# A change to a kernel

A Trainium2 kernel in raw Bass. Each change is traced through the code before it is run; then its result is given, and at the end why.

## The inputs

From the reference program:

~~~python
kernel_name = 'mk_seq_postln_d1_jaxref_r8_7f67aa'
~~~

The reference program's inputs, by name, type and shape:

~~~text
L0_attn_X: float32 [1, 1024, 256]
L0_attn_W_in: float32 [768, 256]
L0_attn_b_in: float32 [768]
L0_attn_W_out: float32 [256, 256]
L0_attn_b_out: float32 [256]
L0_ffn_gate_w: float32 [256, 8]
L0_ffn_fc1_w: float32 [8, 256, 256]
L0_ffn_fc1_b: float32 [8, 256]
L0_ffn_fc2_w: float32 [8, 256, 256]
L0_ffn_fc2_b: float32 [8, 256]
L0_ffn_alpha: float32 [8]
~~~

## The kernel

This version passes the check below. Parts that the changes do not touch are left out, as marked.

~~~python
from contextlib import ExitStack
import numpy as np
import concourse.bass as bass
from concourse import mybir
ALU = mybir.AluOpType
ACT = mybir.ActivationFunctionType
AX_X = mybir.AxisListType.X
F32 = mybir.dt.float32
F32R = mybir.dt.float32r
P = 128
ROPE_THETA = 10000.0
# ... lines 12 to 19 stand in the diff
    E = expert_w.shape[0]
    ROT = 2 * rope_tok.shape[-1]
    HALF = rope_tok.shape[-1]
    NH = S // 512
    TPH = T // NH
    assert (D, KD, NH, E, T) == (256, 2, 2, 8, 8)
    with ExitStack() as ctx:
        def sb(name, shape, dt=F32):
            return ctx.enter_context(nc.sbuf_tensor(name, shape, dt))
        def sem(name):
            return ctx.enter_context(nc.semaphore(name))
        ps = ctx.enter_context(nc.psum_tensor("ps", [P, 8, 512], F32))
        xT = sb("xT", [P, KD, S])
# ... lines 33 to 50 stand in the diff
        wkv_lo = sb("wkv_lo", [P, KD, 2 * D], F32R)
        wq_hi = sb("wq_hi", [P, KD, D + ROT], F32R)
        wq_lo = sb("wq_lo", [P, KD, D + ROT], F32R)
        kv = sb("kv", [P, T, 2 * D])
        ksq = sb("ksq", [P, T])
# ... lines 56 to 61 left out
        qa = sb("qa", [P, NH, 512])
        qb = sb("qb", [P, NH, 512])
        qT = sb("qT", [P, KD, S])
        gT_hi = sb("gT_hi", [P, KD, S], F32R)
        gT_lo = sb("gT_lo", [P, KD, S], F32R)
        z = sb("z", [P, T, D])
        acc = sb("acc", [P, T, D])
        x1 = sb("x1", [P, T, D])
        rot_a, rot_b = (x1[:, i * T // 2:(i + 1) * T // 2, :].rearrange("p t (u r) -> p (t u) r", r=ROT)
                        for i in range(2))
        stats = sb("stats", [P, T, 6])
# ... lines 73 to 78 stand in the diff
        gpad = sb("gpad", [P, KD, P], F32R)
        lgT = sb("lgT", [2 * E, S])
        lgp = sb("lgp", [P, T, 2 * E])
        lg = sb("lg", [P, T, E])
        lg2 = sb("lg2", [P, T, E])
# ... lines 84 to 86 left out
        which = sb("which", [P, 2, T])
# ... lines 88 to 90 left out
        comb = sb("comb", [P, T, E])
        comb_p = sb("comb_p", [P, T, 2 * E])
        combT = sb("combT", [2 * E, S], F32R)
        b2_hi = sb("b2_hi", [2 * E, D], F32R)
        b2_lo = sb("b2_lo", [2 * E, D], F32R)
# ... lines 96 to 141 stand in the diff
                for slot in range(2):
                    sp.wait_ge(w2_ok, pair * 2 + (slot - 1))
                    sp.dma_start(wraw[:, slot, :], expert_w[bass.ds(pair * 2 + slot, 1)].squeeze(0))\
                      .then_inc(l_exp[slot], 16)
            for j in range(T // 2):
                sp.wait_ge(out_ok, 2 * j + 2)
                sp.dma_start(out[2 * j * P:(2 * j + 2) * P, :].rearrange("(t p) d -> p t d", p=P),
                             z[:, 2 * j:2 * j + 2, :]).then_inc(stored, 16)
            sp.wait_ge(stored, 16 * (T // 2))
        @block.gpsimd
        def _(pool):
            g = nc.gpsimd
            g.memset(ident[:], 0.0).then_inc(ident0, 1)
            g.memset(zero[:], 0.0).then_inc(const_ok, 1)
            g.memset(eps[:], LN_EPS).then_inc(const_ok, 1)
            g.memset(raw(gpad[:]), 0.0).then_inc(gpad0, 1)
            pool.wait_ge(ident0, 1)
# ... lines 159 to 193 stand in the diff
                cols = slice(part * 2 * D, (part + 1) * 2 * D)
                src = wraw[:, slot, cols]
                g.tensor_tensor(w_hi[:, slot, cols], src, zero[:].to_broadcast([P, 2 * D]),
                                ALU.add).then_inc(w_part, 1)
                pool.wait_ge(w_part, n_parts)
                g.tensor_tensor(w_lo[:, slot, cols], src, raw(w_hi[:, slot, cols]), ALU.subtract).then_inc(ok, 1)
            pool.wait_ge(const_ok, 1)
            for e in range(2):
                pool.wait_ge(l_exp[e], 16)
                split(e, 0, 2 * e + 1, w1_ok)
                split(e, 1, 2 * e + 2, w2_ok)
            with pool.Fori(1, E // 2) as pair:
# ... lines 206 to 249 stand in the diff
                             bias=eps[:]).then_inc(sd_ok, 1)
            def x1_high(t):
                act.wait_ge(x1T_mm, t + 1)
# ... lines 253 to 282 stand in the diff
            gelu(0, 1, 1, b1[:, 0, :])
            act.wait_ge(gap_ok, 1)
            a.activation(th[:], gap[:], ACT.Tanh, scale=0.5).then_inc(th_ok, 1)
            for n in range(NH):
                for m in range(KD):
                    gelu(1, n, m, b1[:, 1, :])
            for c in range(2):
                act.wait_ge(combT_mm, c + 1)
                a.copy(combT[:, half(c)], ps[0:2 * E, 6 + c, :]).then_inc(combT_ok, 1)
            with act.Fori(1, E // 2) as pair:
                e0 = pair * 2
                a.copy(b1_now[:], b1[:, bass.ds(e0, 2), :]).then_inc(b1_ok, 1)
                act.wait_ge(b1_ok, pair)
                for slot in range(2):
                    for n in range(NH):
                        for m in range(KD):
                            gelu(e0 + slot, n, m, b1_now[:, slot, :])
            for j in range(T // 2):
# ... lines 301 to 319 stand in the diff
                dve.wait_ge(knorm_ok, n + 1)
# ... lines 321 to 348 stand in the diff
                                       in1=rT[:, 0, half(n)], op0=ALU.add, op1=ALU.mult).then_inc(qab_ok, 1)
# ... lines 350 to 362 stand in the diff
            dve.wait_ge(acol_ok, 1)
            for k in range(KD):
                v.tensor_scalar(wo_hi[:, k, :], wout[:, k, :], acol[:, k:k + 1], None,
                                ALU.mult).then_inc(wo_hi_ok, 1)
            for k in range(KD):
                dve.wait_ge(wo_hi_ok, k + 1)
# ... lines 369 to 396 stand in the diff
                                raw(fT_hi[:, :, tile(t)]), ALU.subtract).then_inc(x1_lo_ok, 1)
# ... lines 398 to 413 stand in the diff
                i = 2 * n + m
                dve.wait_ge(g_hi_ok, e * 4 + (i + 1))
                v.tensor_tensor(gT_lo[:, m, half(n)], h[:, i, :], raw(gT_hi[:, m, half(n)]),
                                ALU.subtract).then_inc(g_lo_ok, 1)
            def combine(e, n, first=False):
                for j in (2 * n, 2 * n + 1):
                    dve.wait_ge(y_mm, e * 4 + (j + 1))
                    if not first:
                        dve.wait_ge(y_ok, e * 4 + (j - 3))
                    for t in (2 * j, 2 * j + 1):
                        w = comb[:, t, e:e + 1] if isinstance(e, int) else comb[:, t, bass.ds(e, 1)]
                        last = v.scalar_tensor_tensor(
                            out=acc[:, t, :], in0=ps[:, 4 + j, (t % 2) * D:(t % 2 + 1) * D], scalar=w,
                            in1=(x1 if first else acc)[:, t, :], op0=ALU.mult, op1=ALU.add)
                    last.then_inc(y_ok, 1)
            g_low(0, 0, 0)
            g_low(0, 0, 1)
            g_low(0, 1, 0)
            steps = [0]
            def step(ins):
                steps[0] += 1
                ins.then_inc(route, 1)
# ... lines 436 to 442 stand in the diff
                step(v.reduce_max(top[:, k, :], src[:], axis=AX_X))
                step(v.tensor_tensor(hit[:], src[:], per_tile(top[:, k, :]), ALU.is_equal))
                step(v.tensor_tensor(hit[:], hit[:], order_b, ALU.mult))
                step(v.reduce_max(which[:, k, :], hit[:], axis=AX_X))
                step(v.tensor_tensor(sel[:, k, :, :], order_b, per_tile(which[:, k, :]), ALU.is_equal))
            largest(0, lg)
            step(v.scalar_tensor_tensor(out=lg2[:], in0=sel[:, 0, :, :], scalar=MASKED, in1=lg[:],
                                        op0=ALU.mult, op1=ALU.add))
            largest(1, lg2)
            v.tensor_tensor(gap[:], top[:, 0, :], top[:, 1, :], ALU.subtract).then_inc(gap_ok, 1)
            g_low(0, 1, 1)
            dve.wait_ge(th_ok, 1)
            v.tensor_scalar(wt[:, 0, :], th[:], 0.5, 0.5, ALU.mult, ALU.add)
            step(v.tensor_scalar(wt[:, 1, :], th[:], -0.5, 0.5, ALU.mult, ALU.add))
# ... lines 457 to 463 stand in the diff
            combine(0, 0, first=True)
            for m in range(KD):
                g_low(1, 0, m)
            combine(0, 1, first=True)
            for m in range(KD):
                g_low(1, 1, m)
            combine(1, 0)
            for i, j in enumerate((2, 3, 0, 1)):
                dve.wait_ge(bias_mm, i + 1)
                dve.wait_ge(y_ok, 4 + j + 1 if j < 2 else j + 1)
                for t in (2 * j, 2 * j + 1):
                    last = v.tensor_tensor(acc[:, t, :], ps[:, 4 + j, (t % 2) * D:(t % 2 + 1) * D],
                                           acc[:, t, :], ALU.add)
                last.then_inc(bias_ok, 1)
            dve.wait_ge(bias_ok, 4)
            with dve.Fori(1, E // 2) as pair:
                e0 = pair * 2
                for slot in range(2):
                    for m in range(KD):
                        g_low(e0 + slot, 0, m)
                    combine(e0 + (slot - 1), 1)
                    for m in range(KD):
                        g_low(e0 + slot, 1, m)
                    combine(e0 + slot, 0)
            def last_stats(j):
                dve.wait_ge(y_ok, 4 * (E - 1) + j + 1)
                for t in (2 * j, 2 * j + 1):
                    v.bn_stats(stats[:, t, :], acc[:, t, :]).then_inc(stats2_ok, 1)
# ... lines 492 to 514 stand in the diff
                for k, (lh, ll, rh, rl) in enumerate(terms):
                    nc.tensor.matmul(dst, lh, rh, start=k == 0, stop=False)
# ... lines 517 to 530 stand in the diff
                        pe.wait_ge(kv_ok, 4 + bank + 1)
                    product(ps[:, bank, :], [(wq_hi[:, k, tile(m)], wq_lo[:, k, tile(m)],
                                              fT_hi[:, k, half(n)], fT_lo[:, k, half(n)]) for k in range(KD)])\
                        .then_inc(q_mm, 1)
            pe.wait_ge(wq_lo_ok, 1)
            q_half(0)
            pe.wait_ge(kv_ok, T)
            for t in range(T):
                pe.wait_ge(kv_prod, t + 1)
                pe.wait_ge(krec_ok, t // TPH + 1)
                for k in range(KD):
                    last = nc.tensor.matmul(ps[:, 2 + k, 0:1], z[:, t, tile(k)], krec[:, t:t + 1],
                                            start=t == 0, stop=t == T - 1)
            last.then_inc(a_mm, 1)
# ... lines 545 to 551 stand in the diff
                    pe.wait_ge(z_ok, t - 3)
                product(ps[:, 4 + t % 4, 0:D], [(gT_hi[:, k, tile(t)], gT_lo[:, k, tile(t)],
                                                 wo_hi[:, k, :], wo_lo[:, k, :]) for k in range(KD)])\
                    .then_inc(o_mm, 1)
            def x1_transpose(t):
                pe.wait_ge(x1_ok, t + 1)
                if t >= 2:
                    pe.wait_ge(x1_lo_ok, t - 1)
                for k in range(KD):
                    last = nc.tensor.transpose(ps[:, 2 + t % 2, tile(k)], x1[:, t, tile(k)], ident[:])
                last.then_inc(x1T_mm, 1)
            def fc1(e, slot, n):
                for m in range(KD):
                    if not isinstance(e, int) or e > 0:
                        pe.wait_ge(h_ok, e * 4 + (2 * n + m - 3))
                    product(ps[:, 2 * n + m, :],
# ... lines 568 to 574 stand in the diff
                    if not isinstance(e, int) or e > 0:
                        pe.wait_ge(y_ok, e * 4 + (j - 3))
                    for t in (2 * j, 2 * j + 1):
                        last = product(ps[:, 4 + j, (t % 2) * D:(t % 2 + 1) * D],
                                       [(gT_hi[:, k, tile(t)], gT_lo[:, k, tile(t)],
# ... lines 580 to 593 stand in the diff
                for k in range(KD):
                    nc.tensor.matmul(ps[:, 4 + n, :], gpad[:, k, :], fT_hi[:, k, half(n)], start=k == 0, stop=False)
                    last = nc.tensor.matmul(ps[:, 4 + n, :], gpad[:, k, :], fT_lo[:, k, half(n)],
                                            start=False, stop=k == KD - 1)
                last.then_inc(lg_mm, 1)
            fc1(0, 0, 1)
            pe.wait_ge(lgT_ok, 2)
            for t in range(T):
                last = nc.tensor.transpose(ps[:, 6, t * 2 * E:(t + 1) * 2 * E], lgT[:, tile(t)],
                                           ident[0:2 * E, 0:2 * E])
# ... lines 604 to 611 stand in the diff
            pe.wait_ge(comb_p_ok, 1)
            pe.wait_ge(y_ok, 4)
            for t in range(T):
                last = nc.tensor.transpose(ps[0:2 * E, 6 + t // 4, tile(t % 4)], comb_p[:, t, :], ident[:])
                if t % 4 == 3:
                    last.then_inc(combT_mm, 1)
            pe.wait_ge(w2_ok, 2)
# ... lines 619 to 621 left out
            for j in (2, 3, 0, 1):
                if j < 2:
                    pe.wait_ge(y_ok, 4 + j + 1)
                for t in (2 * j, 2 * j + 1):
                    dst = ps[:, 4 + j, (t % 2) * D:(t % 2 + 1) * D]
                    nc.tensor.matmul(dst, combT[:, tile(t)], b2_hi[:], start=True, stop=False)
                    last = nc.tensor.matmul(dst, combT[:, tile(t)], b2_lo[:], start=False, stop=True)
                last.then_inc(bias_mm, 1)
            with pe.Fori(1, E // 2) as pair:
                e0 = pair * 2
                for slot in range(2):
                    pe.wait_ge(w1_ok, e0 + (slot + 1))
# ... lines 634 to 637 left out
                    pe.wait_ge(w2_ok, e0 + (slot + 1))
                    fc2(e0 + slot, slot, 0)
            fc2(E - 1, 1, 1)
def kernel(**inputs):
# ... lines 642 to 645 left out
    S, D = x.shape
    T, KD, ROT = S // P, D // P, D // 2
    def blocks(m):
        return m.reshape(-1, P, m.shape[-1]).transpose(1, 0, 2)
    w_in, b_in = a["attn_W_in"], a["attn_b_in"]
    swap = np.arange(ROT) ^ 1
    w_q = np.concatenate([w_in[:D], w_in[:ROT][swap]])
    b_q = np.concatenate([b_in[:D], b_in[:ROT][swap]]).reshape(-1, P).T
    inv_freq = (np.float32(1.0) / np.float32(ROPE_THETA) ** (np.arange(0, ROT, 2, dtype=np.float32)
                                                             / np.float32(ROT))).astype(np.float32)
    angle = np.arange(S, dtype=np.float32)[:, None] * inv_freq[None, :]
    cos, sin = np.cos(angle), np.sin(angle)
    rope_tok = np.stack([t.reshape(T, P, ROT // 2).transpose(1, 0, 2) for t in (cos, sin)], axis=1)
    sign = np.where(np.arange(ROT) % 2 == 0, -1.0, 1.0).astype(np.float32)
    rope_t = np.stack([np.repeat(cos, 2, axis=1).T, np.repeat(sin, 2, axis=1).T * sign[:, None]], axis=1)
# ... lines 661 to 683 stand in the diff
    for name, value in arrays.items():
        value = np.ascontiguousarray(value)
        send[f"in_{name}"] = value
        args.append(nc.dram_tensor(f"in_{name}", value.shape, F32, kind="ExternalInput").ap())
    out = nc.dram_tensor("out", (S, D), F32, kind="ExternalOutput")
    layer_kernel(nc, *args, out.ap())
    result = run_bass_kernel_spmd(nc, [send], core_ids=[0])
    return result.results[0]["out"].reshape(1, S, D)
~~~

## The check

Each version is built for the chip and then run in the instruction-level simulator with its race detector on. The run must end, and the outputs must be finite and agree with the reference within bounds. A version can fail by a data race, a semaphore race, a deadlock, NaN or inf, wrong values, a read of memory that it has not written, or a refusal by the build. The simulator fills memory that was never written with NaN and refuses most reads of bytes that still belong to an earlier tile.

## Change 1, to the kernel above

~~~diff
--- before.py
+++ after.py
@@ -12,8 +12,9 @@
 LN_EPS = 1e-5
 NORM_FLOOR = 1e-12
 MASKED = -3.0e38
-def layer_kernel(nc, x_tok, x_t, w_kv_t, w_q_t, w_out_t, b_kv, b_q, b_out, rope_tok, rope_t,
-                 gate_w, expert_w, fc1_b, fc2_b, alpha, tie_order, out):
+WARM_LOADS = 16
+def layer_kernel(nc, x_tok, x_t, w_kv_t, w_q_t, w_out_t, b_rows, rope_tok, rope_t,
+                 columns, expert_w, fc2_b, out):
     _, T, D = x_tok.shape
     S = T * P
     KD = D // P
@@ -33,18 +34,19 @@
         wkv = sb("wkv", [P, KD, 2 * D])
         wq = sb("wq", [P, KD, D + ROT])
         wout = sb("wout", [P, KD, D])
-        bkv = sb("bkv", [P, 2 * D])
-        bq = sb("bq", [P, 3])
-        bout = sb("bout", [P, D])
+        brow = sb("brow", [P, 3 * D])
+        bkv, bout = brow[:, 0:2 * D], brow[:, 2 * D:3 * D]
         rtok = sb("rtok", [P, 2, T, HALF])
         rT = sb("rT", [P, 2, S])
-        gw = sb("gw", [P, KD, E])
         wraw = sb("wraw", [P, 2, 4 * D])
-        b1 = sb("b1", [P, E, KD])
+        cols = sb("cols", [P, columns.shape[1]])
+        bq = cols[:, 0:3]
+        gw = cols[:, 3:3 + KD * E].rearrange("p (k e) -> p k e", k=KD)
+        b1 = cols[:, 3 + KD * E:3 + 2 * KD * E].rearrange("p (e k) -> p e k", k=KD)
+        alp = cols[:, 3 + 2 * KD * E:3 + 2 * KD * E + E]
+        order = cols[:, 3 + 2 * KD * E + E:3 + 2 * KD * E + 2 * E]
         b1_now = sb("b1_now", [P, 2, KD])
         b2 = sb("b2", [2 * E, D])
-        alp = sb("alp", [P, E])
-        order = sb("order", [P, E])
         fT_hi = sb("fT_hi", [P, KD, S], F32R)
         fT_lo = sb("fT_lo", [P, KD, S], F32R)
         wkv_hi = sb("wkv_hi", [P, KD, 2 * D], F32R)
@@ -73,6 +75,7 @@
         mv = sb("mv", [P, T, 2])
         sd = sb("sd", [P, T])
         rstd = sb("rstd", [P, T])
+        shift = sb("shift", [P, T])
         ident = sb("ident", [P, P])
         eps = sb("eps", [P, 1])
         zero = sb("zero", [P, 1])
@@ -96,46 +99,68 @@
         w_hi = sb("w_hi", [P, 2, 4 * D], F32R)
         w_lo = sb("w_lo", [P, 2, 4 * D], F32R)
         h = kv[:, 0:2 * NH, :]
-        l_wkv, l_wq, l_wout, l_bkv, l_bq, l_bout, l_rtok, l_rT, l_small, l_x = (
-            sem(f"l_{n}") for n in "wkv wq wout bkv bq bout rtok rT small x".split())
+        l_wq, l_wout, l_brow, l_rtok, l_rT, l_cols, l_b2, l_x = (
+            sem(f"l_{n}") for n in "wq wout brow rtok rT cols b2 x".split())
+        l_wkv = [sem(f"l_wkv{k}") for k in range(KD)]
         l_xT = [sem(f"l_xT{c}") for c in range(4)]
         l_exp = [sem(f"l_exp{slot}") for slot in range(2)]
         stored = sem("stored")
         wkv_hi_ok, wkv_lo_ok, xT_hi_ok, xT_lo_ok, wq_hi_ok, wq_lo_ok = (
             sem(n) for n in "wkv_hi_ok wkv_lo_ok xT_hi_ok xT_lo_ok wq_hi_ok wq_lo_ok".split())
-        kv_mm, kv_ok, rot_parts, rot_ok, kv_prod, ksq_ok, knorm_ok, kfloor_ok, krec_ok = (
-            sem(n) for n in "kv_mm kv_ok rot_parts rot_ok kv_prod ksq_ok knorm_ok kfloor_ok krec_ok".split())
+        kv_mm, kv_ok, rot_parts, rot_ok, vrot_parts, vrot_ok, kv_prod, ksq_ok, knorm_ok, kfloor_ok, krec_ok = (
+            sem(n) for n in "kv_mm kv_ok rot_parts rot_ok vrot_parts vrot_ok kv_prod ksq_ok knorm_ok kfloor_ok krec_ok".split())
         q_mm, qab_ok, q_rot_ok, q_pass_ok, q_hi_ok, q_lo_ok = (
             sem(n) for n in "q_mm qab_ok q_rot_ok q_pass_ok q_hi_ok q_lo_ok".split())
         a_mm, acol_ok, wo_hi_ok, wo_lo_ok = (sem(n) for n in "a_mm acol_ok wo_hi_ok wo_lo_ok".split())
-        o_mm, res_dbl, res_ok, z_ok, stats_ok, mv_ok, sd_ok, rstd_ok, x1_ok, x1T_mm, x1_hi_ok, x1_lo_ok = (
-            sem(n) for n in "o_mm res_dbl res_ok z_ok stats_ok mv_ok sd_ok rstd_ok x1_ok x1T_mm x1_hi_ok x1_lo_ok".split())
+        o_mm, res_dbl, res_ok, z_ok, stats_ok, mv_ok, sd_ok, rstd_ok, shift_ok, x1_ok, x1T_mm, x1_hi_ok, x1_lo_ok = (
+            sem(n) for n in "o_mm res_dbl res_ok z_ok stats_ok mv_ok sd_ok rstd_ok shift_ok x1_ok x1T_mm x1_hi_ok x1_lo_ok".split())
         ident0, ident_ok, gpad0, gate_hi_ok, gate_ok, b2_hi_ok, b2_ok = (
             sem(n) for n in "ident0 ident_ok gpad0 gate_hi_ok gate_ok b2_hi_ok b2_ok".split())
         lg_mm, lgT_ok, lgp_mm, lgp_ok, route, gap_ok, th_ok, comb_p_ok, combT_mm, combT_ok, bias_mm, bias_ok = (
             sem(n) for n in "lg_mm lgT_ok lgp_mm lgp_ok route gap_ok th_ok comb_p_ok combT_mm combT_ok bias_mm bias_ok".split())
-        const_ok, b1_ok, w_part, w1_ok, w2_ok, fc1_mm, h_ok, g_hi_ok, g_lo_ok, y_mm, y_ok = (
-            sem(n) for n in "const_ok b1_ok w_part w1_ok w2_ok fc1_mm h_ok g_hi_ok g_lo_ok y_mm y_ok".split())
-        stats2_ok, mv2_ok, sd2_ok, rstd2_ok, out_ok = (
-            sem(n) for n in "stats2_ok mv2_ok sd2_ok rstd2_ok out_ok".split())
+        const_ok, b1_ok, w_part, w1_ok, w2_ok, h_ok, g_hi_ok, g_lo_ok, y_mm, y_ok = (
+            sem(n) for n in "const_ok b1_ok w_part w1_ok w2_ok h_ok g_hi_ok g_lo_ok y_mm y_ok".split())
+        fc1_mm = [sem(f"fc1_mm{n}") for n in range(NH)]
+        stats2_ok, mv2_ok, sd2_ok, rstd2_ok, shift2_ok, out_ok = (
+            sem(n) for n in "stats2_ok mv2_ok sd2_ok rstd2_ok shift2_ok out_ok".split())
         def raw(part):
             return part.bitcast(F32)
         def half(n):
             return slice(n * 512, (n + 1) * 512)
         def tile(t):
             return slice(t * P, (t + 1) * P)
+        POOL_ROTATES = ((0, 2), (2, 3), (4, 6), (6, 7))
+        DVE_ROTATES = (3, 7)
+        def pairs(ap):
+            return ap.rearrange("p t (i c) -> p t i c", c=2)
+        def rotary_product(t0, t1, part, c):
+            tiles = slice(t0, t1)
+            return (pairs((rot_a, rot_b)[part][:, tiles, :])[:, :, :, c],
+                    pairs(kv[:, tiles, 0:ROT])[:, :, :, c if part == 0 else 1 - c], rtok[:, part, tiles, :])
+        def rotary_sum(t0, t1, c):
+            tiles = slice(t0, t1)
+            return (pairs(kv[:, tiles, 0:ROT])[:, :, :, c], pairs(rot_a[:, tiles, :])[:, :, :, c],
+                    pairs(rot_b[:, tiles, :])[:, :, :, c])
         block = ctx.enter_context(nc.Block())
         @block.sync
         def _(sp):
-            sp.dma_start(wkv[:], w_kv_t).then_inc(l_wkv, 16)
-            for c in range(4):
-                cols = slice(c * 256, (c + 1) * 256)
-                sp.dma_start(xT[:, :, cols], x_t[:, :, cols]).then_inc(l_xT[c], 16)
+            def load_x_t(c):
+                part = slice(c * 256, (c + 1) * 256)
+                sp.dma_start(xT[:, :, part], x_t[:, :, part]).then_inc(l_xT[c], 16)
+            sp.dma_start(wkv[:, 0, :], w_kv_t[:, 0, :]).then_inc(l_wkv[0], 16)
+            load_x_t(0)
+            sp.dma_start(wkv[:, 1, :], w_kv_t[:, 1, :]).then_inc(l_wkv[1], 16)
+            load_x_t(1)
+            sp.dma_start(brow[:], b_rows.partition_broadcast(P)).then_inc(l_brow, 16)
+            load_x_t(2)
+            load_x_t(3)
             sp.dma_start(rtok[:], rope_tok).then_inc(l_rtok, 16)
             sp.dma_start(wq[:], w_q_t).then_inc(l_wq, 16)
+            sp.dma_start(acc[:], x_tok).then_inc(l_x, 16)
+            sp.dma_start(cols[:], columns).then_inc(l_cols, 16)
             sp.dma_start(rT[:], rope_t).then_inc(l_rT, 16)
             sp.dma_start(wout[:], w_out_t).then_inc(l_wout, 16)
-            sp.dma_start(acc[:], x_tok).then_inc(l_x, 16)
+            sp.dma_start(b2[:], fc2_b).then_inc(l_b2, 16)
             for e in range(2):
                 sp.dma_start(wraw[:, e, :], expert_w[e]).then_inc(l_exp[e], 16)
             with sp.Fori(1, E // 2) as pair:
@@ -159,35 +184,28 @@
             g.affine_select(out=ident[:], in_=ident[:], compare_op=ALU.not_equal, fill=1.0, base=0,
                             pattern=[[-1, P]], channel_multiplier=1).then_inc(ident_ok, 1)
             pool.wait_ge(l_rtok, 16)
-            for j in range(T // 2):
-                two = slice(2 * j, 2 * j + 2)
-                k_pair = kv[:, two, 0:ROT].rearrange("p t (i c) -> p t i c", c=2)
-                a_pair = rot_a[:, two, :].rearrange("p t (i c) -> p t i c", c=2)
-                b_pair = rot_b[:, two, :].rearrange("p t (i c) -> p t i c", c=2)
-                pool.wait_ge(kv_ok, 2 * j + 2)
+            for i, (t0, t1) in enumerate(POOL_ROTATES):
+                pool.wait_ge(kv_ok, t1)
                 for c in range(2):
-                    g.tensor_tensor(a_pair[:, :, :, c], k_pair[:, :, :, c], rtok[:, 0, two, :], ALU.mult)
-                    g.tensor_tensor(b_pair[:, :, :, c], k_pair[:, :, :, 1 - c], rtok[:, 1, two, :],
-                                    ALU.mult).then_inc(rot_parts, 1)
-                pool.wait_ge(rot_parts, 2 * j + 2)
-                g.tensor_tensor(k_pair[:, :, :, 0], a_pair[:, :, :, 0], b_pair[:, :, :, 0], ALU.subtract)
-                g.tensor_tensor(k_pair[:, :, :, 1], a_pair[:, :, :, 1], b_pair[:, :, :, 1],
-                                ALU.add).then_inc(rot_ok, 1)
-            pool.wait_ge(l_x, 16)
-            g.tensor_tensor(acc[:], acc[:], acc[:], ALU.add).then_inc(res_dbl, 1)
-            pool.wait_ge(l_bout, 16)
-            pool.wait_ge(res_dbl, 1)
-            g.tensor_tensor(acc[:], acc[:], bout[:].unsqueeze(1).to_broadcast([P, T, D]),
-                            ALU.add).then_inc(res_ok, 1)
+                    g.tensor_tensor(*rotary_product(t0, t1, 0, c), ALU.mult)
+                    g.tensor_tensor(*rotary_product(t0, t1, 1, c), ALU.mult).then_inc(rot_parts, 1)
+                pool.wait_ge(rot_parts, 2 * i + 2)
+                pool.wait_ge(ksq_ok, t1)
+                g.tensor_tensor(*rotary_sum(t0, t1, 0), ALU.subtract)
+                g.tensor_tensor(*rotary_sum(t0, t1, 1), ALU.add).then_inc(rot_ok, 1)
+            pool.wait_ge(l_brow, 16)
             for n in range(NH):
-                pool.wait_ge(qab_ok, 2 * n + 2)
-                g.tensor_tensor(qT[:, 0, half(n)], qa[:, n, :], qb[:, n, :], ALU.add).then_inc(q_rot_ok, 1)
-            pool.wait_ge(l_small, 5 * 16)
+                pool.wait_ge(res_dbl, n + 1)
+                four = slice(n * TPH, (n + 1) * TPH)
+                g.tensor_tensor(acc[:, four, :], acc[:, four, :], bout.unsqueeze(1).to_broadcast([P, TPH, D]),
+                                ALU.add).then_inc(res_ok, 1)
+            pool.wait_ge(l_cols, 16)
             pool.wait_ge(gpad0, 1)
-            g.tensor_copy(gpad[:, :, 0:E], gw[:]).then_inc(gate_hi_ok, 1)
+            g.tensor_copy(gpad[:, :, 0:E], gw).then_inc(gate_hi_ok, 1)
+            pool.wait_ge(l_b2, 16)
             g.tensor_copy(b2_hi[:], b2[:]).then_inc(b2_hi_ok, 1)
             pool.wait_ge(gate_hi_ok, 1)
-            g.tensor_tensor(gpad[:, :, E:2 * E], gw[:], raw(gpad[:, :, 0:E]), ALU.subtract).then_inc(gate_ok, 1)
+            g.tensor_tensor(gpad[:, :, E:2 * E], gw, raw(gpad[:, :, 0:E]), ALU.subtract).then_inc(gate_ok, 1)
             pool.wait_ge(b2_hi_ok, 1)
             g.tensor_tensor(b2_lo[:], b2[:], raw(b2_hi[:]), ALU.subtract).then_inc(b2_ok, 1)
             def split(slot, part, n_parts, ok):
@@ -206,44 +224,47 @@
                 e0 = pair * 2
                 for slot in range(2):
                     pool.wait_ge(l_exp[slot], pair * 16 + 16)
-                    pool.wait_ge(fc1_mm, e0 * 4 + (4 * slot - 4))
+                    pool.wait_ge(fc1_mm[1], e0 * 2 + (2 * slot - 2))
                     split(slot, 0, e0 * 2 + (2 * slot + 1), w1_ok)
                     pool.wait_ge(y_mm, e0 * 4 + (4 * slot - 4))
                     split(slot, 1, e0 * 2 + (2 * slot + 2), w2_ok)
         @block.scalar
         def _(act):
             a = nc.scalar
-            act.dma_start(bkv[:], b_kv.partition_broadcast(P)).then_inc(l_bkv, 16)
-            act.dma_start(bq[:], b_q).then_inc(l_bq, 16)
-            act.dma_start(bout[:], b_out.partition_broadcast(P)).then_inc(l_bout, 16)
-            act.dma_start(gw[:], gate_w).then_inc(l_small, 16)
-            act.dma_start(b1[:], fc1_b).then_inc(l_small, 16)
-            act.dma_start(b2[:], fc2_b).then_inc(l_small, 16)
-            act.dma_start(alp[:], alpha.partition_broadcast(P)).then_inc(l_small, 16)
-            act.dma_start(order[:], tie_order.partition_broadcast(P)).then_inc(l_small, 16)
-            act.wait_ge(l_wkv, 16)
-            a.copy(wkv_hi[:], wkv[:]).then_inc(wkv_hi_ok, 1)
-            for c in range(4):
-                cols = slice(c * 256, (c + 1) * 256)
+            def x_high(c):
+                part = slice(c * 256, (c + 1) * 256)
                 act.wait_ge(l_xT[c], 16)
-                a.copy(fT_hi[:, :, cols], xT[:, :, cols]).then_inc(xT_hi_ok, 1)
+                a.copy(fT_hi[:, :, part], xT[:, :, part]).then_inc(xT_hi_ok, 1)
+            for k in range(KD):
+                act.wait_ge(l_wkv[k], 16)
+                a.copy(wkv_hi[:, k, :], wkv[:, k, :]).then_inc(wkv_hi_ok, 1)
+                x_high(k)
+            x_high(2)
+            x_high(3)
             act.wait_ge(l_wq, 16)
             a.copy(wq_hi[:], wq[:]).then_inc(wq_hi_ok, 1)
             for t in range(T):
-                act.wait_ge(rot_ok, t // 2 + 1)
-                a.activation(gT_lo[:, t // TPH, (t % TPH) * D:(t % TPH + 1) * D], kv[:, t, 0:D], ACT.Square, accum_out=ksq[:, t:t + 1]).then_inc(ksq_ok, 1)
+                act.wait_ge(kv_ok, t + 1)
+                a.activation(gT_lo[:, t // TPH, (t % TPH) * D:(t % TPH + 1) * D], kv[:, t, 0:D], ACT.Square,
+                             accum_out=ksq[:, t:t + 1]).then_inc(ksq_ok, 1)
                 if t % TPH == TPH - 1:
                     act.wait_ge(ksq_ok, t + 1)
                     q4 = slice(t - TPH + 1, t + 1)
                     a.activation(knorm[:, q4], ksq[:, q4], ACT.Sqrt).then_inc(knorm_ok, 1)
-            act.wait_ge(l_bq, 16)
+                if t in (3, 5):
+                    if t == 3:
+                        act.wait_ge(l_x, 16)
+                    four = slice((t - 3) // 2 * TPH, ((t - 3) // 2 + 1) * TPH)
+                    a.mul(acc[:, four, :], acc[:, four, :], 2.0).then_inc(res_dbl, 1)
+            act.wait_ge(l_cols, 16)
             for n in range(NH):
                 act.wait_ge(q_mm, 3 * n + 3)
                 a.activation(qT[:, 1, half(n)], ps[:, (6, 1)[n], :], ACT.Identity,
                              bias=bq[:, 1:2]).then_inc(q_pass_ok, 1)
+                act.wait_ge(q_rot_ok, n + 1)
+                a.copy(gT_hi[:, 0, half(n)], qT[:, 0, half(n)]).then_inc(q_hi_ok, 1)
                 act.wait_ge(q_pass_ok, n + 1)
-                act.wait_ge(q_rot_ok, n + 1)
-                a.copy(gT_hi[:, :, half(n)], qT[:, :, half(n)]).then_inc(q_hi_ok, 1)
+                a.copy(gT_hi[:, 1, half(n)], qT[:, 1, half(n)]).then_inc(q_hi_ok, 1)
             def root(j):
                 act.wait_ge(mv_ok, 2 * j + 2)
                 a.activation(sd[:, 2 * j:2 * j + 2], mv[:, 2 * j:2 * j + 2, 1], ACT.Sqrt,
@@ -253,30 +274,35 @@
                 a.copy(fT_hi[:, :, tile(t)], ps[:, 2 + t % 2, 0:D].rearrange("p (k c) -> p k c", k=KD))\
                  .then_inc(x1_hi_ok, 1)
             act.wait_ge(const_ok, 2)
+            def normalise(j, src, dst, shifts, done):
+                act.wait_ge(shifts, j + 1)
+                for t in (2 * j, 2 * j + 1):
+                    a.activation(dst[:, t, :], src[:, t, :], ACT.Identity, scale=rstd[:, t:t + 1],
+                                 bias=shift[:, t:t + 1]).then_inc(done, 1)
             root(0)
-            root(1)
-            x1_high(0)
-            x1_high(1)
-            root(2)
-            x1_high(2)
-            x1_high(3)
-            root(3)
-            for t in range(4, T):
-                x1_high(t)
+            normalise(0, z, x1, shift_ok, x1_ok)
+            for j in range(1, T // 2):
+                root(j)
+                x1_high(2 * j - 2)
+                x1_high(2 * j - 1)
+                normalise(j, z, x1, shift_ok, x1_ok)
             def gelu(e, n, m, bias):
                 i = 2 * n + m
-                act.wait_ge(fc1_mm, e * 4 + (i + 1))
+                act.wait_ge(fc1_mm[n], e * 2 + (m + 1))
                 if not isinstance(e, int) or e > 0:
                     act.wait_ge(g_lo_ok, e * 4 + (i - 3))
                 a.activation(h[:, i, :], ps[:, i, :], ACT.Gelu, bias=bias[:, m:m + 1]).then_inc(h_ok, 1)
                 act.wait_ge(h_ok, e * 4 + (i + 1))
+                if isinstance(e, int) and e == 1 and n == 0:
+                    act.wait_ge(y_mm, 2)
                 a.copy(gT_hi[:, m, half(n)], h[:, i, :]).then_inc(g_hi_ok, 1)
-            act.wait_ge(l_small, 5 * 16)
             gelu(0, 0, 0, b1[:, 0, :])
+            gelu(0, 0, 1, b1[:, 0, :])
+            x1_high(T - 2)
+            x1_high(T - 1)
             for n in range(NH):
                 act.wait_ge(lg_mm, n + 1)
                 a.copy(lgT[:, half(n)], ps[0:2 * E, 4 + n, :]).then_inc(lgT_ok, 1)
-            gelu(0, 0, 1, b1[:, 0, :])
             gelu(0, 1, 0, b1[:, 0, :])
             act.wait_ge(lgp_mm, 1)
             a.copy(lgp[:], ps[:, 6, 0:T * 2 * E].rearrange("p (t c) -> p t c", t=T)).then_inc(lgp_ok, 1)
@@ -301,19 +327,37 @@
                 act.wait_ge(mv2_ok, 2 * j + 2)
                 a.activation(sd[:, 2 * j:2 * j + 2], mv[:, 2 * j:2 * j + 2, 1], ACT.Sqrt,
                              bias=eps[:]).then_inc(sd2_ok, 1)
+                normalise(j, acc, z, shift2_ok, out_ok)
         @block.vector
         def _(dve):
             v = nc.vector
+            def kv_low(k):
+                dve.wait_ge(wkv_hi_ok, k + 1)
+                v.tensor_tensor(wkv_lo[:, k, :], wkv[:, k, :], raw(wkv_hi[:, k, :]),
+                                ALU.subtract).then_inc(wkv_lo_ok, 1)
             def x_low(c):
-                cols = slice(c * 256, (c + 1) * 256)
+                part = slice(c * 256, (c + 1) * 256)
                 dve.wait_ge(xT_hi_ok, c + 1)
-                v.tensor_tensor(fT_lo[:, :, cols], xT[:, :, cols], raw(fT_hi[:, :, cols]),
+                v.tensor_tensor(fT_lo[:, :, part], xT[:, :, part], raw(fT_hi[:, :, part]),
                                 ALU.subtract).then_inc(xT_lo_ok, 1)
             def kv_out(t):
                 dve.wait_ge(kv_mm, t + 1)
-                v.tensor_tensor(kv[:, t, :], ps[:, t % 4, :], bkv[:], ALU.add).then_inc(kv_ok, 1)
+                v.tensor_tensor(kv[:, t, :], ps[:, t % 4, :], bkv, ALU.add).then_inc(kv_ok, 1)
+            def rotate(t):
+                i = DVE_ROTATES.index(t)
+                dve.wait_ge(kv_ok, t + 1)
+                for c in range(2):
+                    v.tensor_tensor(*rotary_product(t, t + 1, 0, c), ALU.mult)
+                    v.tensor_tensor(*rotary_product(t, t + 1, 1, c), ALU.mult).then_inc(vrot_parts, 1)
+                dve.wait_ge(vrot_parts, 2 * i + 2)
+                dve.wait_ge(ksq_ok, t + 1)
+                v.tensor_tensor(*rotary_sum(t, t + 1, 0), ALU.subtract)
+                v.tensor_tensor(*rotary_sum(t, t + 1, 1), ALU.add).then_inc(vrot_ok, 1)
             def kv_product(t):
-                dve.wait_ge(rot_ok, t // 2 + 1)
+                if t in DVE_ROTATES:
+                    dve.wait_ge(vrot_ok, DVE_ROTATES.index(t) + 1)
+                else:
+                    dve.wait_ge(rot_ok, [t < t1 for _, t1 in POOL_ROTATES].index(True) + 1)
                 v.tensor_tensor(z[:, t, :], kv[:, t, 0:D], kv[:, t, D:2 * D], ALU.mult).then_inc(kv_prod, 1)
             def k_reciprocal(n):
                 q4 = slice(n * TPH, (n + 1) * TPH)
@@ -321,28 +365,34 @@
                 v.tensor_scalar(kfloor[:, q4], knorm[:, q4], NORM_FLOOR, None, ALU.max).then_inc(kfloor_ok, 1)
                 dve.wait_ge(kfloor_ok, n + 1)
                 v.reciprocal(krec[:, q4], kfloor[:, q4]).then_inc(krec_ok, 1)
-            dve.wait_ge(wkv_hi_ok, 1)
-            v.tensor_tensor(wkv_lo[:], wkv[:], raw(wkv_hi[:]), ALU.subtract).then_inc(wkv_lo_ok, 1)
+            kv_low(0)
             x_low(0)
+            kv_low(1)
             x_low(1)
-            dve.wait_ge(l_bkv, 16)
+            dve.wait_ge(l_brow, 16)
             kv_out(0)
             x_low(2)
             kv_out(1)
             x_low(3)
             kv_out(2)
+            kv_out(3)
+            dve.wait_ge(l_rtok, 16)
+            rotate(3)
+            kv_out(4)
             dve.wait_ge(wq_hi_ok, 1)
             v.tensor_tensor(wq_lo[:], wq[:], raw(wq_hi[:]), ALU.subtract).then_inc(wq_lo_ok, 1)
-            kv_out(3)
+            kv_product(0)
+            kv_out(5)
+            kv_product(1)
+            kv_product(2)
+            kv_out(6)
+            kv_product(3)
+            k_reciprocal(0)
+            kv_out(7)
+            rotate(7)
+            k_reciprocal(1)
             for t in range(4, T):
-                kv_out(t)
-                kv_product(t - 4)
-            kv_product(4)
-            kv_product(5)
-            k_reciprocal(0)
-            kv_product(6)
-            kv_product(7)
-            k_reciprocal(1)
+                kv_product(t)
             def q_rotate(n):
                 dve.wait_ge(q_mm, 3 * n + 1)
                 v.scalar_tensor_tensor(out=qa[:, n, :], in0=ps[:, (4, 7)[n], :], scalar=bq[:, 0:1],
@@ -350,13 +400,17 @@
                 dve.wait_ge(q_mm, 3 * n + 2)
                 v.scalar_tensor_tensor(out=qb[:, n, :], in0=ps[:, (5, 0)[n], :], scalar=bq[:, 2:3],
                                        in1=rT[:, 1, half(n)], op0=ALU.add, op1=ALU.mult).then_inc(qab_ok, 1)
+                dve.wait_ge(qab_ok, 2 * n + 2)
+                v.tensor_tensor(qT[:, 0, half(n)], qa[:, n, :], qb[:, n, :], ALU.add).then_inc(q_rot_ok, 1)
             def q_low(n):
-                dve.wait_ge(q_hi_ok, n + 1)
-                v.tensor_tensor(gT_lo[:, :, half(n)], qT[:, :, half(n)], raw(gT_hi[:, :, half(n)]),
-                                ALU.subtract).then_inc(q_lo_ok, 1)
-            dve.wait_ge(l_bq, 16)
+                for k in range(KD):
+                    dve.wait_ge(q_hi_ok, 2 * n + k + 1)
+                    v.tensor_tensor(gT_lo[:, k, half(n)], qT[:, k, half(n)], raw(gT_hi[:, k, half(n)]),
+                                    ALU.subtract).then_inc(q_lo_ok, 1)
+            dve.wait_ge(l_cols, 16)
             dve.wait_ge(l_rT, 16)
             q_rotate(0)
+            q_low(0)
             dve.wait_ge(a_mm, 1)
             v.tensor_copy(acol[:], ps[:, 2:4, 0]).then_inc(acol_ok, 1)
             dve.wait_ge(l_wout, 16)
@@ -369,28 +423,25 @@
                 v.scalar_tensor_tensor(out=wo_lo[:, k, :], in0=wout[:, k, :], scalar=acol[:, k:k + 1],
                                        in1=raw(wo_hi[:, k, :]), op0=ALU.mult,
                                        op1=ALU.subtract).then_inc(wo_lo_ok, 1)
-            q_low(0)
             q_rotate(1)
             q_low(1)
-            def norm_stats(t, got, done):
-                v.bn_stats(stats[:, t, :], z[:, t, :]).then_inc(got, 1)
-                dve.wait_ge(got, t + 1)
-                v.bn_aggr(mv[:, t, :], stats[:, t, :]).then_inc(done, 1)
             def first_sum(j):
                 for t in (2 * j, 2 * j + 1):
                     dve.wait_ge(o_mm, t + 1)
                     v.tensor_tensor(z[:, t, :], ps[:, 4 + t % 4, 0:D], acc[:, t, :], ALU.add).then_inc(z_ok, 1)
                 for t in (2 * j, 2 * j + 1):
                     dve.wait_ge(z_ok, t + 1)
-                    norm_stats(t, stats_ok, mv_ok)
-            def normalise(j, dst, roots, recs, done):
+                    v.bn_stats(stats[:, t, :], z[:, t, :]).then_inc(stats_ok, 1)
+                for t in (2 * j, 2 * j + 1):
+                    dve.wait_ge(stats_ok, t + 1)
+                    v.bn_aggr(mv[:, t, :], stats[:, t, :]).then_inc(mv_ok, 1)
+            def norm_scales(j, roots, recs, done):
                 two = slice(2 * j, 2 * j + 2)
                 dve.wait_ge(roots, j + 1)
                 v.reciprocal(rstd[:, two], sd[:, two]).then_inc(recs, 1)
                 dve.wait_ge(recs, j + 1)
-                for t in (2 * j, 2 * j + 1):
-                    v.tensor_scalar(dst[:, t, :], z[:, t, :], mv[:, t, 0:1], rstd[:, t:t + 1],
-                                    ALU.subtract, ALU.mult).then_inc(done, 1)
+                v.scalar_tensor_tensor(out=shift[:, two], in0=mv[:, two, 0], scalar=-1.0, in1=rstd[:, two],
+                                       op0=ALU.mult, op1=ALU.mult).then_inc(done, 1)
             def x1_low(t):
                 dve.wait_ge(x1_hi_ok, t + 1)
                 v.tensor_tensor(fT_lo[:, :, tile(t)], ps[:, 2 + t % 2, 0:D].rearrange("p (k c) -> p k c", k=KD),
@@ -398,16 +449,14 @@
             dve.wait_ge(res_ok, 1)
             first_sum(0)
             first_sum(1)
-            normalise(0, x1, sd_ok, rstd_ok, x1_ok)
-            first_sum(2)
-            normalise(1, x1, sd_ok, rstd_ok, x1_ok)
-            x1_low(0)
-            x1_low(1)
-            first_sum(3)
-            normalise(2, x1, sd_ok, rstd_ok, x1_ok)
-            x1_low(2)
-            x1_low(3)
-            normalise(3, x1, sd_ok, rstd_ok, x1_ok)
+            norm_scales(0, sd_ok, rstd_ok, shift_ok)
+            dve.wait_ge(res_ok, 2)
+            for j in range(2, T // 2):
+                first_sum(j)
+                norm_scales(j - 1, sd_ok, rstd_ok, shift_ok)
+                x1_low(2 * j - 4)
+                x1_low(2 * j - 3)
+            norm_scales(T // 2 - 1, sd_ok, rstd_ok, shift_ok)
             for t in range(4, T):
                 x1_low(t)
             def g_low(e, n, m):
@@ -436,7 +485,7 @@
                 dve.wait_ge(route, steps[0])
             def per_tile(ap):
                 return ap.unsqueeze(2).to_broadcast([P, T, E])
-            order_b = order[:].unsqueeze(1).to_broadcast([P, T, E])
+            order_b = order.unsqueeze(1).to_broadcast([P, T, E])
             dve.wait_ge(lgp_ok, 1)
             step(v.tensor_tensor(lg[:], lgp[:, :, 0:E], lgp[:, :, E:2 * E], ALU.add))
             def largest(k, src):
@@ -457,7 +506,7 @@
             v.tensor_tensor(hit[:], sel[:, 0, :, :], per_tile(wt[:, 0, :]), ALU.mult)
             step(v.tensor_tensor(lg2[:], sel[:, 1, :, :], per_tile(wt[:, 1, :]), ALU.mult))
             step(v.tensor_tensor(lg[:], hit[:], lg2[:], ALU.add))
-            step(v.tensor_tensor(comb[:], lg[:], alp[:].unsqueeze(1).to_broadcast([P, T, E]), ALU.mult))
+            step(v.tensor_tensor(comb[:], lg[:], alp.unsqueeze(1).to_broadcast([P, T, E]), ALU.mult))
             step(v.tensor_copy(comb_p[:, :, 0:E].bitcast(F32R), comb[:]))
             v.tensor_tensor(comb_p[:, :, E:2 * E], comb[:], comb_p[:, :, 0:E], ALU.subtract)\
              .then_inc(comb_p_ok, 1)
@@ -492,23 +541,15 @@
                 for t in (2 * j, 2 * j + 1):
                     dve.wait_ge(stats2_ok, t + 1)
                     v.bn_aggr(mv[:, t, :], stats[:, t, :]).then_inc(mv2_ok, 1)
-            def last_norm(j):
-                two = slice(2 * j, 2 * j + 2)
-                dve.wait_ge(sd2_ok, j + 1)
-                v.reciprocal(rstd[:, two], sd[:, two]).then_inc(rstd2_ok, 1)
-                dve.wait_ge(rstd2_ok, j + 1)
-                for t in (2 * j, 2 * j + 1):
-                    v.tensor_scalar(z[:, t, :], acc[:, t, :], mv[:, t, 0:1], rstd[:, t:t + 1],
-                                    ALU.subtract, ALU.mult).then_inc(out_ok, 1)
             last_stats(0)
             last_stats(1)
-            last_norm(0)
-            last_norm(1)
+            norm_scales(0, sd2_ok, rstd2_ok, shift2_ok)
+            norm_scales(1, sd2_ok, rstd2_ok, shift2_ok)
             combine(E - 1, 1)
             last_stats(2)
             last_stats(3)
-            last_norm(2)
-            last_norm(3)
+            norm_scales(2, sd2_ok, rstd2_ok, shift2_ok)
+            norm_scales(3, sd2_ok, rstd2_ok, shift2_ok)
         @block.tensor
         def _(pe):
             def product(dst, terms):
@@ -517,14 +558,23 @@
                     nc.tensor.matmul(dst, lh, rl, start=False, stop=False)
                     last = nc.tensor.matmul(dst, ll, rh, start=False, stop=k == len(terms) - 1)
                 return last
-            pe.wait_ge(wkv_lo_ok, 1)
+            def stay_warm(n):
+                for _ in range(n):
+                    nc.tensor.matmul(ps[:, 7, 0:P], ident[:], ident[:], start=True, stop=True)
+            pe.wait_ge(ident_ok, 1)
+            stay_warm(WARM_LOADS)
             for t in range(T):
                 pe.wait_ge(xT_lo_ok, t // 2 + 1)
                 if t >= 4:
                     pe.wait_ge(kv_ok, t - 3)
-                product(ps[:, t % 4, :], [(fT_hi[:, k, tile(t)], fT_lo[:, k, tile(t)],
-                                           wkv_hi[:, k, :], wkv_lo[:, k, :]) for k in range(KD)])\
-                    .then_inc(kv_mm, 1)
+                for k in range(KD):
+                    if t == 0:
+                        pe.wait_ge(wkv_lo_ok, k + 1)
+                    f_hi, f_lo = fT_hi[:, k, tile(t)], fT_lo[:, k, tile(t)]
+                    nc.tensor.matmul(ps[:, t % 4, :], f_hi, wkv_hi[:, k, :], start=k == 0, stop=False)
+                    nc.tensor.matmul(ps[:, t % 4, :], f_hi, wkv_lo[:, k, :], start=False, stop=False)
+                    last = nc.tensor.matmul(ps[:, t % 4, :], f_lo, wkv_hi[:, k, :], start=False, stop=k == KD - 1)
+                last.then_inc(kv_mm, 1)
             def q_half(n):
                 for m, bank in zip((0, 2, 1), ((4, 5, 6), (7, 0, 1))[n]):
                     if bank < 4:
@@ -545,7 +595,7 @@
             q_half(1)
             pe.wait_ge(wo_lo_ok, KD)
             for t in range(T):
-                pe.wait_ge(q_lo_ok, t // TPH + 1)
+                pe.wait_ge(q_lo_ok, KD * (t // TPH + 1))
                 if t == 3:
                     pe.wait_ge(qab_ok, 3)
                 if t >= 4:
@@ -568,7 +618,7 @@
                             [(w_hi[:, slot, k * D + m * P:k * D + (m + 1) * P],
                               w_lo[:, slot, k * D + m * P:k * D + (m + 1) * P],
                               fT_hi[:, k, half(n)], fT_lo[:, k, half(n)]) for k in range(KD)])\
-                        .then_inc(fc1_mm, 1)
+                        .then_inc(fc1_mm[n], 1)
             def fc2(e, slot, n):
                 pe.wait_ge(g_lo_ok, e * 4 + (2 * n + 2))
                 for j in (2 * n, 2 * n + 1):
@@ -580,14 +630,17 @@
                                          w_hi[:, slot, (2 + k) * D:(3 + k) * D],
                                          w_lo[:, slot, (2 + k) * D:(3 + k) * D]) for k in range(KD)])
                     last.then_inc(y_mm, 1)
-            pe.wait_ge(ident_ok, 1)
             for t in range(4):
                 x1_transpose(t)
             pe.wait_ge(w1_ok, 1)
             pe.wait_ge(x1_lo_ok, 4)
             fc1(0, 0, 0)
-            for t in range(4, T):
-                x1_transpose(t)
+            x1_transpose(4)
+            x1_transpose(5)
+            pe.wait_ge(w1_ok, 2)
+            fc1(1, 1, 0)
+            x1_transpose(6)
+            x1_transpose(7)
             pe.wait_ge(gate_ok, 1)
             pe.wait_ge(x1_lo_ok, T)
             for n in range(NH):
@@ -604,8 +657,6 @@
             last.then_inc(lgp_mm, 1)
             pe.wait_ge(w2_ok, 1)
             fc2(0, 0, 0)
-            pe.wait_ge(w1_ok, 2)
-            fc1(1, 1, 0)
             pe.wait_ge(lgp_ok, 1)
             fc2(0, 0, 1)
             fc1(1, 1, 1)
@@ -661,23 +712,25 @@
     E = a["ffn_gate_w"].shape[1]
     experts = np.concatenate([a["ffn_fc1_w"].reshape(E, KD, P, D), a["ffn_fc2_w"].reshape(E, KD, P, D)],
                              axis=1).transpose(0, 2, 1, 3).reshape(E, P, 4 * D)
+    columns = np.concatenate([
+        b_q,
+        blocks(a["ffn_gate_w"]).reshape(P, -1),
+        a["ffn_fc1_b"].reshape(E, KD, P).transpose(2, 0, 1).reshape(P, -1),
+        np.broadcast_to(a["ffn_alpha"], (P, E)),
+        np.broadcast_to(np.arange(E, 0, -1, dtype=np.float32), (P, E)),
+    ], axis=1)
     arrays = {
         "x_tok": x.reshape(T, P, D).transpose(1, 0, 2),
         "x_t": blocks(x.T),
         "w_kv_t": blocks(w_in[D:].T),
         "w_q_t": blocks(w_q.T),
         "w_out_t": blocks(a["attn_W_out"].T),
-        "b_kv": b_in[D:],
-        "b_q": b_q,
-        "b_out": a["attn_b_out"],
+        "b_rows": np.concatenate([b_in[D:], a["attn_b_out"]]),
         "rope_tok": rope_tok,
         "rope_t": rope_t,
-        "gate_w": blocks(a["ffn_gate_w"]),
+        "columns": columns,
         "expert_w": experts,
-        "fc1_b": a["ffn_fc1_b"].reshape(E, KD, P).transpose(2, 0, 1),
         "fc2_b": np.concatenate([a["ffn_fc2_b"]] * 2),
-        "alpha": a["ffn_alpha"],
-        "tie_order": np.arange(E, 0, -1).astype(np.float32),
     }
     nc = bacc.Bacc("TRN2", target_bir_lowering=False, num_devices=1)
     send, args = {}, []
~~~

### Trace

1. The hunks, in order.
- Constants and signature: `WARM_LOADS`; bias and small inputs packed into `b_rows` and `columns`.
- Buffers: `brow`, `cols` with views `bkv`, `bout`, `bq`, `gw`, `b1`, `alp`, `order`; new `shift`.
- Semaphores: `l_wkv[k]`, `l_brow`, `l_cols`, `l_b2`, `vrot_*`, `shift_ok`, `shift2_ok`, `fc1_mm[n]`.
- Helpers and SP: rotary helpers; all loads on SP.
- Pool: four rotations, bias half of the residual, gate and b2 preparation, `fc1_mm[1]` waits.
- ACT: split input copies, squares before rotation, residual doubling, q split, `normalise`, reordered gelu.
- DVE: rotations of tiles 3 and 7, the q sum, `norm_scales`, new interleaving, last norms.
- PE: warm matmuls in bank 7, the kv loop, `q_lo_ok` counts, `fc1(1, 1, 0)` moved up.
- Host: packing.

2. Packing. Is every view's offset right? `cols` is 3+16+16+8+8 = 51 wide, and the host concatenates `b_q`, gate (k,e), fc1 bias (e,k), alpha and order in that order, matching `cols[:, 3:19]`, `19:35`, `35:43`, `43:51`. `brow` is 512+256. The local `cols = slice` names are renamed `part` in SP, ACT and DVE; the one left is inside `split`, local to it. Space barely moves: the views replace the old buffers and `shift` adds 32 bytes per partition.

3. Load waits. Pool waits `l_brow`, `l_cols`, `l_b2`; DVE waits `l_brow` before `kv_out(0)`, and `l_cols` before `q_rotate(0)`; ACT waits `l_cols` before `q_pass`. Each semaphore has one DMA, so 16 means landed. The later `b1`, `alp` and `order` reads sit behind those waits on the same engines.

4. Start of PE. `ident_ok` is waited before the 16 matmuls into `ps[:, 7, 0:P]`; nothing reads them, and `q_half(1)` later starts bank 7 afresh. For t=0, `wkv_lo_ok` 1 then 2 come from `kv_low(0)`, `kv_low(1)`, both before `kv_out(0)` on DVE. t=4 needs `xT_lo_ok` 3 and `kv_ok` 1, both reachable.

5. Squares against rotation. Could ACT square a half-rotated tile? ACT waits `kv_ok` t+1 and the in-place sums wait `ksq_ok` t1 (Pool) or t+1 (DVE). The rotation keeps each pair's norm, so `ksq` has the same value. Pool counts: `rot_parts` 2, 4, 6, 8 for i=0..3. DVE counts: `vrot_parts` 2 and 4. The uncounted rot_a product precedes the counted one on the same queue, which the Trainium skill gives as strict FIFO for ScalarE, VectorE and GpSimdE.

6. `kv_product` indices: t=0,1 give `rot_ok` 1; t=2 gives 2; t=4,5 give 3; t=6 gives 4; t=3,7 use `vrot_ok` 1, 2. Does DVE block itself? `kv_product(0)` needs Pool range (0,2), which needs `kv_ok` 2; `kv_product(2)` needs `kv_ok` 3; both are earlier. `rotate(7)` needs `ksq_ok` 8, available after `kv_out(7)`. No cycle.

7. Residual. ACT doubles tiles 0..3 at t=3 after `l_x`, and 4..7 at t=5: (5-3)//2=1. Pool adds bias after `res_dbl` n+1; DVE waits `res_ok` 1 before `first_sum(0)` and `(1)`, and 2 before `first_sum(2)`. Closed.

8. q path. DVE adds qa+qb after `qab_ok` 2n+2; ACT emits two `q_hi_ok` per half; `q_low` waits 1,2 then 3,4; PE waits `q_lo_ok` 2 for t<4 and 4 after. `q_low(0)` now precedes the `a_mm` wait: ACT needs only `q_mm` 3 and `q_rot_ok` 1, and `q_half(0)` precedes the a matmuls. `gT_lo`'s square scratch was written by ACT before its `q_hi_ok`. For o products, banks 4 to 6 are drained through the q_lo chain, and bank 7 by `qab_ok` 3.

9. First norm. shift = -mean*rstd, and ACT computes rstd*z+shift, the same value up to rounding. Per-partition scale and bias are legal operands of ACTIVATE per the Trainium skill's ScalarE page. rot_a and rot_b alias `x1`, now written by ACT: its `shift_ok` wait follows DVE's `rot_ok`/`vrot_ok` waits. Closed.

10. Is there a cycle among ACT, DVE and PE there? o products 4..7 need `z_ok` 1..4, from `first_sum(0)` and `(1)`. `normalise(0)` gives `x1_ok` 2; transposes 0,1; `x1_high` 0,1; DVE reaches `norm_scales(1)` after `first_sum(2)`, with `sd_ok` 2 from `root(1)` issued before `x1_high(0)`. `x1_low(0)` follows. Middle trip j=2: `root(2)` precedes `x1_high(2)`, so `norm_scales(2)` is fed before `x1_low(2)`. Last: `x1_high(4)` and `(5)` need transposes 4 and 5, issued after `fc1(0,0,0)`, which needs `x1_lo_ok` 4. `normalise(3)` needs `shift_ok` 4, issued before `x1_low(4)`. All progress.

11. Moved `fc1(1, 1, 0)`. It waits `w1_ok` 2 (Pool's splits need no PE result) and `h_ok` 1, 2 before overwriting banks 0, 1. ACT issues gelu(0,0,0) and (0,0,1) before `x1_high(6)`, and PE issues transpose 6 after; their needs are `fc1_mm[0]` 1 and 2, already given. Transpose 6 needs `x1_ok` 7 and `x1_lo_ok` 5, both available.

12. Can gelu(1,0,m) overwrite `gT_hi` half 0 while `fc2(0,0,0)` reads it? fc1 no longer implies fc2, but `act.wait_ge(y_mm, 2)` covers both j=0 and j=1. `h` reuse waits `g_lo_ok` 1+m. Half 1 is safe: `fc1(1,1,1)` follows `fc2(0,0,1)`, and `fc1_mm[1]` 3 implies it.

13. Split counter. gelu waits `fc1_mm[n]` e*2+m+1. Pool, pair 1: `fc1_mm[1]` 2 for slot 0 and 4 for slot 1; pair 3: 10 and 12. n=1 is issued after n=0 of the same expert in the printed prologue; inside the loop the lines are left out.

14. Transpose banks 2, 3 against `fc1(0,0,1)`: `pe.wait_ge(x1_lo_ok, T)` stands before it. lg uses banks 4, 5 after first_sum drained them.

15. Tail. ACT j=0 waits `mv2_ok` 2, then `shift2_ok` 1; DVE gives `norm_scales(0)` after both stats calls. ACT reads `acc` tiles 0..3 while `combine(E-1, 1)` writes 4..7. `out_ok` still counts two per pair, as SP's stores need.

16. Forecast. No fault was met. The riskiest new access is the early gelu's copy over `gT_hi` for expert 1, closed by `act.wait_ge(y_mm, 2)`. A pass is expected; what remains is the loop lines left out and small rounding in routing.

Verdict before the run: it passes the check (chance of passing: 88 in 100).

### Result

The version passed the check.

## Why change 1 passed

A near version failed with a data race:

~~~text
RaceCondition: Single-core race (core 0)
READ(kv) without proper synchronization with prior op WRITE(kv) which is DVE instruction #10, but this READ is only synchronized with DVE instructions through #4.
Prior Instruction I-509 : DVE TensorTensor wait:S[kv_mm]>=4 out=[dt.float32@kv_set+1536:[[4096, 128], [1, 512]]] in=[dt.float32@ps_set+1536:[[4096, 128], [1, 512]], dt.float32@brow_set:[[768, 128], [1, 512]]] op=AluOpType.add  update:S[kv_ok]++1
Current Instruction I-511 : DVE TensorTensor wait:S[l_rtok]>=16 out=[dt.float32@x1_set+384:[[2048, 128], [2, 64]]] in=[dt.float32@kv_set+1536:[[4096, 128], [2, 64]], dt.float32@rtok_set+192:[[1024, 128], [1, 64]]] op=AluOpType.mult 
~~~

From that version to this one:

~~~diff
--- before.py
+++ after.py
@@ -287,6 +287,4 @@
                 x1_high(2 * j - 1)
                 normalise(j, z, x1, shift_ok, x1_ok)
-            x1_high(T - 2)
-            x1_high(T - 1)
             def gelu(e, n, m, bias):
                 i = 2 * n + m
@@ -300,8 +298,10 @@
                 a.copy(gT_hi[:, m, half(n)], h[:, i, :]).then_inc(g_hi_ok, 1)
             gelu(0, 0, 0, b1[:, 0, :])
+            gelu(0, 0, 1, b1[:, 0, :])
+            x1_high(T - 2)
+            x1_high(T - 1)
             for n in range(NH):
                 act.wait_ge(lg_mm, n + 1)
                 a.copy(lgT[:, half(n)], ps[0:2 * E, 4 + n, :]).then_inc(lgT_ok, 1)
-            gelu(0, 0, 1, b1[:, 0, :])
             gelu(0, 1, 0, b1[:, 0, :])
             act.wait_ge(lgp_mm, 1)
@@ -346,4 +346,5 @@
             def rotate(t):
                 i = DVE_ROTATES.index(t)
+                dve.wait_ge(kv_ok, t + 1)
                 for c in range(2):
                     v.tensor_tensor(*rotary_product(t, t + 1, 0, c), ALU.mult)
~~~

The passing kernel holds at the new same-engine hand-off on DVE. `kv_out(3)` writes `kv[:, 3, :]`, and the next call, `rotate(3)`, reads `kv[:, 3, 0:ROT]`. The line that orders them is `dve.wait_ge(kv_ok, t + 1)` in `rotate`: `kv_ok` must reach 4, which is the increment on that very write. For tile 7 it must reach 8.

The near version lacks this line, and its message names the pair. I-509 waits `kv_mm` >= 4 and writes `kv_set+1536`, which is 3 × 512, tile 3. I-511 reads `kv_set+1536` with step 2, holding only the `l_rtok` wait. DVE was known complete only through #4: counting the queue, #4 is `x_low(1)`, whose `xT_lo_ok` 2 PE awaited before the fourth kv product, and #10 is `kv_out(3)`.

The rule comes from the message, and the Trainium skill's VectorE page agrees: program order and the DRAIN do not make a same-engine read-after-write safe. The stale reads it measured were a statistic operand and the writer's tail; whether this read of a row's front goes stale on a chip is not run.

The later in-place sums are covered by `vrot_parts` and `ksq_ok`, and `kv_product` by `vrot_ok` or `rot_ok`.

The trace in hindsight. The forecast was right. Steps 5 and 6 carried the rotation, yet neither closed the place the near run broke: step 5 cites `kv_ok` t+1 for ACT, and step 6 lists only `ksq_ok` 8 for `rotate(7)`. The DVE wait on `kv_ok` inside `rotate` was never tested, so the pass was reached without its closest risk.

Steps 11 and 12 did settle the early `fc1(1, 1, 0)`, with `h_ok` 1 and 2, and `act.wait_ge(y_mm, 2)`. Step 13 rested partly on loop lines left out; the pass settles that doubt for the simulator only.

To carry over. When work moves onto the engine that produces its input, check that a wait or an explicit drain before the consumer covers the producer (by its own increment or that of a later compute instruction on its engine); on VectorE, program order does not cover a read of what the preceding instruction wrote.
